# A change to a kernel

A Trainium2 kernel in raw Bass. Each change is traced through the code before it is run; then its result is given, and at the end why.

## The inputs

From the reference program:

~~~python
kernel_name = 'mk_perceiver_d2_seqx_r8_75a08e'
~~~

The reference program's inputs, by name, type and shape:

~~~text
x: float32 [8, 32, 256]
ctx_2048: float32 [8, 512, 256]
mask_BxS2_bk0: bool [8, 512]
L0_xattn_ln_w: float32 [256]
L0_xattn_ln_b: float32 [256]
L0_xattn_wq: float32 [2048, 256]
L0_xattn_wq_scale: float32 []
L0_xattn_q_in_scale: float32 [256]
L0_xattn_wqx: float32 [2048, 256]
L0_xattn_wqx_scale: float32 []
L0_xattn_qx_in_scale: float32 [256]
L0_xattn_wk: float32 [1024, 256]
L0_xattn_wk_scale: float32 []
L0_xattn_k_in_scale: float32 [256]
L0_xattn_wv: float32 [1024, 256]
L0_xattn_wv_scale: float32 []
L0_xattn_v_in_scale: float32 [256]
L0_xattn_w_kv_x: float32 [2048, 256]
L0_xattn_qln_w: float32 [128]
L0_xattn_qln_b: float32 [128]
L0_xattn_kln_w: float32 [128]
L0_xattn_kln_b: float32 [128]
L0_xattn_qxln_w: float32 [128]
L0_xattn_qxln_b: float32 [128]
L0_xattn_kxln_w: float32 [128]
L0_xattn_kxln_b: float32 [128]
L0_xattn_wproj: float32 [256, 4096]
L0_xattn_proj_w_scale: float32 []
L0_xattn_proj_in_scale: float32 []
L0_xattn_proj_smooth: float32 [4096]
L0_attn_Wxproj: float32 [129, 256]
L0_attn_Winproj: float32 [64, 256]
L0_attn_Woutproj: float32 [256, 64]
L0_attn_conv_w: float32 [256, 1, 4]
L0_attn_conv_b: float32 [256]
L0_attn_A_log: float32 [64]
L0_attn_D: float32 [256]
L0_ffn_Wr: float32 [256, 8]
L0_ffn_Wg: float32 [8, 256, 256]
L0_ffn_Wu: float32 [8, 256, 256]
L0_ffn_Wd: float32 [8, 256, 256]
L1_attn_Wq: float32 [256, 256]
L1_attn_Wk: float32 [256, 64]
L1_attn_Wv: float32 [256, 64]
L1_attn_Wo: float32 [256, 256]
L1_ffn_lut: float32 [16]
L1_ffn_gate_idx: int32 [688, 256]
L1_ffn_up_idx: int32 [688, 256]
L1_ffn_down_idx: int32 [256, 688]
~~~

## The kernel

This version passes the check below. Parts that the changes do not touch are left out, as marked.

~~~python
from contextlib import ExitStack
import concourse.bass as bass
from concourse import mybir
fp32 = mybir.dt.float32
fp32r = mybir.dt.float32r
bf16 = mybir.dt.bfloat16
u16 = mybir.dt.uint16
u8 = mybir.dt.uint8
i32 = mybir.dt.int32
ALU = mybir.AluOpType
ACT = mybir.ActivationFunctionType
AX = mybir.AxisListType.X
DS = bass.DynSlice
B, S, C, NK = 8, 32, 256, 512
T = B * S
TT, CT, KT = T // 128, C // 128, NK // 128
# ... lines 17 to 24 left out
INTER, IPAD = 688, 768
IT = IPAD // 128
LUTN = 16
NLUT = 3 * CT * IPAD
# ... lines 29 to 32 left out
for _name, _w in [("ln_w", CT), ("ln_b", CT), ("in_scale", 4 * CT), ("qln_w", 1), ("qln_b", 1), ("kln_w", 1),
                  ("kln_b", 1), ("qxln_w", 1), ("qxln_b", 1), ("kxln_w", 1), ("kxln_b", 1), ("smooth", 2 * NH),
                  ("conv_w", 4 * CT), ("conv_b", CT), ("ssm_d", CT), ("w_scale", 4), ("proj_w_scale", 1),
                  ("proj_in_scale", 1), ("lut", LUTN), ("a_log", 1)]:
    COL[_name] = slice(_n, _n + _w)
# ... lines 38 to 40 left out
for _name, _w in [("ident", 128), ("ones", 128), ("center", 128), ("mixed", S), ("cos", S), ("sin", S), ("iota", LUTN)]:
    CONST[_name] = slice(_n, _n + _w)
# ... lines 43 to 45 left out
WORDS = [
# ... lines 47 to 61 left out
    ("lutw", NLUT, LOOP, LATE, "xs"), ("luttmp", 3 * CT * IPAD, LOOP, LATE),
    ("idx", NLUT // 4, LOOP, LATE), ("low_bit", NLUT // 4, LOOP, LATE),
    ("keysT", CT * B * NK, TAIL, LATE), ("mask", 2 * TT * NK, TAIL, LATE),
    ("h", TT * C, TAIL, LATE), ("hT", CT * T, TAIL, LATE), ("maskraw", TT * NK // 4, TAIL, TAIL),
# ... lines 66 to 68 left out
    ("ffn", 2 * IT * T, LATE, LATE), ("rot", 2 * 512 + 2 * 2 * 128 + 2 * 256 + 2 * C, LATE, LATE),
# ... lines 70 to 96 left out
def build(nc, io, out):
    ctx = ExitStack()
    with ctx:
# ... lines 100 to 111 left out
        PS = ctx.enter_context(nc.psum_tensor("PS", [128, 4096], fp32))
# ... lines 113 to 127 left out
        def bank(n, *dims):
            v = PS[:, n * 512:(n + 1) * 512]
            if len(dims) == 2:
                return v[:, 0:dims[0] * dims[1]].rearrange("p (a b) -> p a b", a=dims[0])
            if len(dims) == 3:
                return v[:, 0:dims[0] * dims[1] * dims[2]].rearrange("p (a b c) -> p a b c", a=dims[0], b=dims[1])
            return v
# ... lines 135 to 155 left out
        lut_gap = small(LUTN // 2)
# ... lines 157 to 167 left out
        h, hT = buf("h", TT, C), buf("hT", CT, T)
# ... lines 169 to 199 left out
        lut_added = [sem("lut_added0"), sem("lut_added1"), sem("lut_added2")]
# ... lines 201 to 217 left out
        def stats(dve, step, n, srcs, k):
            for i, src in enumerate(srcs):
# ... lines 220 to 275 left out
        idx = buf("idx", 3, CT * IPAD, dtype=u8)
        lutt = buf("luttmp", 3, CT * IPAD)
        low_bit = buf("low_bit", 3, CT * IPAD, dtype=u8)
        idx_raw = buf("luttmp", 3, CT * IPAD, dtype=i32)
        lutw = buf("lutw", 3, CT * IPAD)
# ... lines 281 to 292 left out
        def keep_clock(n, nb):
            for _ in range(n):
                nc.tensor.matmul(bank(nb), busy[:, 0:128], busy, start=True, stop=True)
        def loop_pe(pe, turn, mix_core, scores_core):
# ... lines 297 to 380 left out
            def project_core(parts):
# ... lines 382 to 384 left out
                for part in parts:
                    pe.wait_ge(catc_ready, part + 1)
                    for i in range(4 * part, 4 * part + 4):
                        for j in range(TT):
                            last = nc.tensor.matmul(o[:, j, :], catc[:, i, j * 128:j * 128 + 128], wpc[:, i, :],
                                                    start=i == 0 and j == 0, stop=i == NH - 1, skip_group_check=True)
# ... lines 391 to 534 left out
        def leaf(act, k, m):
# ... lines 536 to 539 left out
            else:
                act.wait_ge(lut_added[m], 16 * (k - 1))
            nc.scalar.activation(lutt[:, m, :], low_bit[:, m, :], ACT.Identity, scale=lut_gap[:, k:k + 1],
                                 bias=col("lut", 2 * k)).then_inc(lut_leaf, 1)
        def term(dve, k, m):
            dve.wait_ge(lut_leaf, 3 * k + m + 1)
            nc.vector.scalar_tensor_tensor(lutt[:, m, :] if k else lutw[:, m, :], idx[:, m, :], float(2 * k),
                                           lutt[:, m, :], ALU.is_equal, ALU.mult).then_inc(lut_term, 1)
        def add_terms(pool, k):
            for m in range(3):
                pool.wait_ge(lut_term, 3 * k + m + 1)
                pool.dma_start(lutw[:, m, :], lutt[:, m, :], accum_op=ALU.add).then_inc(lut_added[m], 16)
# ... lines 552 to 566 left out
        def loop_dve(dve, self_step, quantize_core):
# ... lines 568 to 682 left out
            def quantize_values(p, hf):
                heads = slice(8 * hf, 8 * hf + 8)
# ... lines 685 to 732 left out
            quantize_heads(6, 4, slice(0, NH))
            dve.wait_ge(pctx, 16)
            for hf in range(2):
                heads = slice(8 * hf, 8 * hf + 8)
# ... lines 737 to 739 left out
            for hf in range(2):
                dve.wait_ge(v_full, 8 + hf)
                quantize_heads(7, 7 if hf else 3, slice(8 * hf, 8 * hf + 8))
# ... lines 743 to 745 left out
            dve.wait_ge(catx_ready, 9)
            nc.vector.memset(nt[:, 29:30], 0.0).then_inc(loop_over, 1)
        keysT_all, keys_all = buf("keysT", CT, B, NK), buf("keys", B, KT, C)
        o_ = [0]
        def ssm(*dims):
            n = 1
            for d in dims:
                n *= d
            view = buf("moe", *dims, skip=o_[0])
            o_[0] += n
            return view
        w_ssm, w_ssmo = buf("ssmw", CT, 4 * SSM), buf("ssmw", C, skip=4 * CT * SSM)[0:SSM, :]
        hpad, xc, diagD = buf("hpad", CT, B, S + 3), ssm(CT, T), ssm(CT, 128)
        sx, sy, sz, su, sa = (ssm(T)[0:SSM, :] for _ in range(5))
        wr = buf("ssmw", CT, NE, skip=4 * CT * SSM + C)
        assert o_[0] <= 2 * 2 * CT * T, o_
        wgu = [buf(name, 2, CT * C, skip=2 * k * CT * C) for name in ("gu_a", "gu_b") for k in range(2)]
        wdn = buf("down", NE, CT * C)
        wgu_lo = [buf(name, 2, CT * C, skip=2 * k * CT * C, dtype=fp32r) for name in ("gu_a", "gu_b") for k in range(2)]
        wgu_hi = [buf("gu_hi", 2, CT * C, skip=2 * k * CT * C, dtype=fp32r) for k in range(2)]
        hT_hi, hT_lo = buf("hT_hi", CT, T, dtype=fp32r), buf("hT_lo", CT, T, dtype=fp32r)
        hT_hi_ready, hT_split, gu_hi_ready, gu_split = (sem(n) for n in (
            "hT_hi_ready", "hT_split", "gu_hi_ready", "gu_split"))
        sg = [buf("moe", CT, T, skip=2 * k * CT * T) for k in range(2)]
        am = [buf("moe", CT, T, skip=(2 * k + 1) * CT * T) for k in range(2)]
        mask = buf("mask", TT, NK)
        negm = buf("mask", TT, NK, skip=TT * NK)
        mask_u8 = buf("maskraw", TT, NK, dtype=u8)
        mask_raw = buf("maskraw", TT, NK // 4, dtype=i32)
        pr = buf("probs", TT, NK)
        pT = buf("probs", TT, KT * 128, skip=TT * NK)
        r_ = [0]
        def rot(*dims):
            n = 1
            for d in dims:
                n *= d
            view = buf("rot", *dims, skip=r_[0])
            r_[0] += n
            return view
        wq_r, wk_r, wv_r, wo_r = rot(CT, 512), rot(2 * CT, 128), rot(CT, 256), rot(2, C)
        qr = buf("rotact", 4, T)
        kr, kt2 = buf("rotact", T, skip=2048), buf("rotact", T, skip=2304)
        vr = buf("rotact", TT, 256, skip=2560)
        rs_ = buf("probs", 32, 32)
        rp_ = buf("rotact", 32, 32, skip=3072)
        oT = buf("probs", 2, T, skip=1024)
        sgf, hm = buf("ffn", IT, T), buf("ffn", IT, T, skip=IT * T)
        ld_w = {n: sem("ld_" + n) for n in ("ssm", "keysT", "keys", "mask", "rot")}
        ld_e, ld_down = [sem(f"ld_experts{n}") for n in range(4)], sem("ld_down")
        x_ready, turned, hT_ready, diag_d, hpad_zero = (sem(n) for n in (
            "x_ready", "turned", "hT_ready", "diag_d", "hpad_zero"))
        ssm_p, conv_ready, ssm_x, soft_in, soft_out, decay, hm_ready, ssm_out_full = (sem(n) for n in (
            "ssm_p", "conv_ready", "ssm_x", "soft_in", "soft_out", "decay", "hm_ready", "ssm_out_full"))
        route_full, gap_ready, gap_exp, gu_full, silu_ready, act_ready, down_full, moe_added = (sem(n) for n in (
            "route_full", "gap_ready", "gap_exp", "gu_full", "silu_ready", "act_ready", "down_full", "moe_added"))
        mask_ready, sc_full, sc_shift, sc_exp, pt_full, pt_ready, read_full = (sem(n) for n in (
            "mask_ready", "sc_full", "sc_shift", "sc_exp", "pt_full", "pt_ready", "read_full"))
        qkv_full, rot_ready, v_ready, rsc_full, rsc_shift, rsc_exp, rp_ready, rmix_full, oT_ready, wo_full = (
            sem(n) for n in ("qkv_full", "rot_ready", "v_ready", "rsc_full", "rsc_shift", "rsc_exp", "rp_ready",
                             "rmix_full", "oT_ready", "wo_full"))
        ffn_full, ffn_silu, ffn_ready, ffn_out, stored = (sem(n) for n in (
            "ffn_full", "ffn_silu", "ffn_ready", "ffn_out", "stored"))
        oT_ready_act, pt_ready_act = sem("oT_ready_act"), sem("pt_ready_act")
        XC = {"proj": 1, "ssm": 2, "moe": 3, "read": 5, "rot": 7, "ffn": 9}
        ITEMS = [(e, (0, 1)) for e in range(NE - 2)] + [(e, (j,)) for j in range(TT) for e in (NE - 2, NE - 1)]
        def tokens(halves):
            return slice(128 * halves[0], 128 * halves[-1] + 128)
        def same_place(n):
# ... lines 814 to 823 stand in the diff
            sp.dma_start(w_ssm, io["ssm_in"]).then_inc(ld_w["ssm"], 16)
            sp.dma_start(w_ssmo, io["ssm_out"]).then_inc(ld_w["ssm"], 16)
            sp.dma_start(wr, io["router"]).then_inc(ld_w["ssm"], 16)
            sp.wait_ge(kx_full, 64)
            for e in range(4):
                sp.dma_start(wgu[e], io["gate_up"][e]).then_inc(ld_e[e], 16)
            sp.wait_ge(st_full, 32)
            sp.dma_start(wdn, io["down"]).then_inc(ld_down, 16)
            sp.wait_ge(loop_over, 3)
            for j in range(TT):
                for b4 in range(4):
                    sp.dma_start(mask_raw[32 * b4:32 * b4 + 32, j, :],
                                 io["mask"][4 * j + b4:4 * j + b4 + 1, :].broadcast_to([32, NK // 4])).then_inc(ld_w["mask"], 16)
            sp.wait_ge(proj_out, 2)
            for b in range(B):
                sp.dma_start(keysT_all[:, :, b, :], io["ctxT"][b]).then_inc(ld_w["keysT"], 16)
            for b in range(4):
                sp.dma_start(keys_all[:, b, :, :], io["ctx"][b]).then_inc(ld_w["keys"], 16)
            for e in range(4, NE):
                sp.wait_ge(gu_full, 2 * (e - 4) + 2)
                sp.dma_start(wgu[e - 4], io["gate_up"][e]).then_inc(ld_e[e - 4], 16)
                sp.dma_start(keys_all[:, e, :, :], io["ctx"][e]).then_inc(ld_w["keys"], 16)
            sp.wait_ge(x_ready, XC["moe"] + 1)
            sp.dma_start(wq_r, io["wq_rot"]).then_inc(ld_w["rot"], 16)
            sp.dma_start(wk_r.rearrange("p (a c) n -> p a c n", a=2), io["wk_rot"]).then_inc(ld_w["rot"], 16)
            sp.dma_start(wv_r, io["wv_rot"]).then_inc(ld_w["rot"], 16)
            sp.dma_start(wo_r, io["wo_rot"]).then_inc(ld_w["rot"], 16)
            for j in range(TT):
                sp.wait_ge(x_ready, XC["ffn"] + j)
                sp.dma_start(out[:, j, :], x[:, j, :]).then_inc(stored, 16)
            sp.wait_ge(stored, 16 * TT)
        def tail_pe(pe):
            def turn_norm(k, banks):
                for j in range(TT):
                    pe.wait_ge(ln_done, 2 * k + j)
                    for c in range(CT):
                        last = nc.tensor.transpose(bank(banks[j], CT, 128)[:, c, :], h[:, j, c * 128:c * 128 + 128], ident)
                    last.then_inc(turned, 1)
            keep_clock(14, 7)
            turn_norm(1, (1, 6))
            pe.wait_ge(ld_w["ssm"], 48)
            pe.wait_ge(hT_ready, 1)
            for i in (2, 0, 1):
                o = bank(2 + i // 2)[0:SSM, (i % 2) * T:(i % 2) * T + T]
                for c in range(CT):
                    last = nc.tensor.matmul(o, w_ssm[:, c, i * SSM:(i + 1) * SSM], hpad[:, c, :, 3:S + 3],
                                            start=c == 0, stop=c == CT - 1)
                if i != 0:
                    last.then_inc(ssm_p, 1)
            pe.wait_ge(conv_ready, 1)
            for c in range(CT):
                last = nc.tensor.matmul(bank(4)[0:SSM, 0:T], w_ssm[:, c, 3 * SSM:4 * SSM], xc[:, c, :],
                                        start=c == 0, stop=c == CT - 1)
            last.then_inc(ssm_x, 1)
            pe.wait_ge(diag_d, 1)
            o = bank(5, TT, C)
            for j in range(TT):
                for c in range(CT):
                    nc.tensor.matmul(o[:, j, c * 128:c * 128 + 128], xc[:, c, j * 128:j * 128 + 128],
                                     diagD[:, c, :], start=j == 0 and c == 0, stop=False, skip_group_check=True)
            pe.wait_ge(hm_ready, 1)
            for j in range(TT):
                last = nc.tensor.matmul(o[:, j, :], sz[:, j * 128:j * 128 + 128], w_ssmo, start=False, stop=True,
                                        skip_group_check=True)
            last.then_inc(ssm_out_full, 1)
            keep_clock(11, 6)
            turn_norm(2, (6, 3))
            pe.wait_ge(hT_ready, 2)
            o = bank(7, TT, NE)
            for j in range(TT):
                for c in range(CT):
                    last = nc.tensor.matmul(o[:, j, :], hT[:, c, j * 128:j * 128 + 128], wr[:, c, :],
                                            start=c == 0, stop=c == CT - 1)
            last.then_inc(route_full, 1)
            def gate_up(n):
# ... lines 899 to 907 left out
                for i in range(2):
                    o = bank(gate_bank(n) + i, CT, T)
                    for m in range(CT):
                        for c in range(CT):
                            w = slice(c * C + m * 128, c * C + m * 128 + 128)
                            if not split:
                                last = nc.tensor.matmul(o[:, m, t], wgu[e % 4][:, i, w], hT[:, c, t], start=c == 0,
# ... lines 915 to 946 left out
            down(8)
            down(9)
            def turn_half(k, j):
                pe.wait_ge(ln_done, 2 * k + j)
                for c in range(CT):
                    last = nc.tensor.transpose(bank(TURNED[k, j], CT, 128)[:, c, :], h[:, j, c * 128:c * 128 + 128], ident)
                last.then_inc(turned, 1)
            def read_scores(j):
                pe.wait_ge(hT_ready, 3 + j)
                for c in range(CT):
                    for b in range(4 * j, 4 * j + 4):
                        q0 = 32 * (b % 4)
                        last = nc.tensor.matmul(bank(SCORED[j])[q0:q0 + 32, :], hT[:, c, b * S:b * S + S], keysT_all[:, c, b, :],
                                                start=c == 0, stop=c == CT - 1, skip_group_check=True)
                last.then_inc(sc_full, 1)
            def turn_probs(j):
                pe.wait_ge(sc_exp, j + 1)
                for t in range(KT):
                    last = nc.tensor.transpose(bank(PROBED[j], KT, 128)[:, t, :], pr[:, j, t * 128:t * 128 + 128], ident)
                last.then_inc(pt_full, 1)
            def read_mix(j):
                pe.wait_ge(pt_ready_act, j + 1)
                for t in range(KT):
                    for b in range(4 * j, 4 * j + 4):
                        q0 = 32 * (b % 4)
                        last = nc.tensor.matmul(bank(READ[j])[q0:q0 + 32, 0:C], pT[:, j, t * 128 + q0:t * 128 + q0 + 32],
                                                keys_all[:, b, t, :], start=t == 0, stop=t == KT - 1,
                                                skip_group_check=True)
                last.then_inc(read_full, 1)
            turn_half(3, 0)
            pe.wait_ge(ld_w["keysT"], 16 * B)
            read_scores(0)
            turn_half(3, 1)
            read_scores(1)
            turn_probs(0)
            pe.wait_ge(ld_w["keys"], 16 * B)
            pe.wait_ge(moe_added, 11)
            read_mix(0)
            turn_probs(1)
            read_mix(1)
            def rotary_inputs(j):
                t = slice(128 * j, 128 * j + 128)
                pe.wait_ge(hT_ready, 5 + j)
                for a in range(2):
                    for c in range(CT):
                        last = nc.tensor.matmul(bank(KEYED[j], 4, 128)[:, a, :], wk_r[:, a * CT + c, :], hT[:, c, t],
                                                start=c == 0, stop=c == CT - 1)
                last.then_inc(qkv_full, 1)
                for a in range(4):
                    for c in range(CT):
                        last = nc.tensor.matmul(bank(ASKED[j], 4, 128)[:, a, :], wq_r[:, c, a * 128:(a + 1) * 128],
                                                hT[:, c, t], start=c == 0, stop=c == CT - 1)
                last.then_inc(qkv_full, 1)
                for c in range(CT):
                    last = nc.tensor.matmul(bank(VALUED[j])[:, 0:256], hT[:, c, t], wv_r[:, c, :],
                                            start=c == 0, stop=c == CT - 1)
                last.then_inc(qkv_full, 1)
            def rotary_scores(j):
                pe.wait_ge(rot_ready, j + 1)
                if j:
                    pe.wait_ge(rsc_shift, 1)
                for g in range(4):
                    for b in range(4 * j, 4 * j + 4):
                        q0 = 32 * (b % 4)
                        last = nc.tensor.matmul(bank(4 + g)[q0:q0 + 32, 0:128],
                                                kr[32 * g:32 * g + 32, b * S:b * S + S],
                                                qr[32 * g:32 * g + 32, :, b * S:b * S + S], start=True, stop=True)
# ... lines 1014 to 1020 stand in the diff
                    for g in range(4):
                        for a in range(2):
                            last = nc.tensor.matmul(bank(MIXED[j][b4])[32 * g:32 * g + 32, 0:64],
                                                    vr[q0:q0 + 32, j, 128 * a + 32 * g:128 * a + 32 * g + 32],
                                                    rpv[q0:q0 + 32, g, j, a], start=a == 0, stop=a == 1)
                last.then_inc(rmix_full, 1)
            def rotary_out(j):
                pe.wait_ge(oT_ready_act, j + 1)
                for h2 in range(2):
                    last = nc.tensor.matmul(bank(PROJECTED[j])[:, 0:C], oT[:, h2, j * 128:j * 128 + 128], wo_r[:, h2, :],
                                            start=h2 == 0, stop=h2 == 1)
                last.then_inc(wo_full, 1)
            turn_half(4, 0)
            pe.wait_ge(sc_shift, 2)
            pe.wait_ge(ld_w["rot"], 64)
            rotary_inputs(0)
            turn_half(4, 1)
# ... lines 1038 to 1078 stand in the diff
                last = nc.scalar.activation(diagD[:, c, :], ident, ACT.Copy, scale=col("ssm_d", c))
            last.then_inc(diag_d, 1)
            act_rstd(act, step, TT, 7)
            step(nc.scalar.activation(negA[0:SSM, :], col("a_log")[0:SSM, :], ACT.Exp))
            step(nc.scalar.activation(negA[0:SSM, :], negA[0:SSM, :], ACT.Copy, scale=-1.0))
            act.wait_ge(ssm_p, 1)
            step(nc.scalar.activation(sy, bank(3)[0:SSM, 0:T], ACT.Abs))
            step(nc.scalar.activation(sy, sy, ACT.Exp, scale=-1.0))
            nc.scalar.activation(sy, sy, ACT.Ln, bias=ones[0:SSM, 0:1]).then_inc(soft_out, 1)
            act.wait_ge(soft_in, 1)
            nc.scalar.activation(sa, sx, ACT.Exp, scale=negA[0:SSM, :]).then_inc(decay, 1)
            def hi_of_experts(e):
                act.wait_ge(ld_e[e % 4], 16 * (e // 4 + 1))
                if e > 1:
                    act.wait_ge(gu_full, 2 * e - 2)
                nc.scalar.activation(wgu_hi[e % 2], wgu[e % 4], ACT.Copy).then_inc(gu_hi_ready, 1)
            hi_of_experts(0)
            hi_of_experts(1)
            act_rstd(act, step, TT, 8)
            act.wait_ge(hT_ready, 2)
            nc.scalar.activation(hT_hi, hT, ACT.Copy).then_inc(hT_hi_ready, 1)
            act.wait_ge(gap_ready, 1)
            nc.scalar.activation(gate2[:, 0, :], gate2[:, 1, :], ACT.Exp).then_inc(gap_exp, 1)
            def silu(n):
                k, t = n % 2, tokens(ITEMS[n][1])
                act.wait_ge(gu_full, 2 * n + 1)
                if n > 1:
                    act.wait_ge(act_ready, same_place(n) + 1)
                nc.scalar.activation(sg[k][:, :, t], bank(gate_bank(n), CT, T)[:, :, t], ACT.Silu).then_inc(silu_ready, 1)
            nc.scalar.preload_act_table(ACT.Silu)
            for n in range(len(ITEMS)):
                silu(n)
                if n + 2 < NE - 2:
                    hi_of_experts(n + 2)
                if 1 <= n <= 3:
                    leaf(act, LUTN // 2 - 1, n - 1)
            nc.scalar.preload_act_table_set("natural_log_exp_and_others")
            def half_rstd(k, j):
                act.wait_ge(ln_var, 2 * k + 4 + j)
                step(nc.scalar.activation(rs0[:, j:j + 1], mv[:, j, 1:2], ACT.Ln, bias=eps))
                nc.scalar.activation(rs0[:, j:j + 1], rs0[:, j:j + 1], ACT.Exp, scale=-0.5).then_inc(ln_rstd, 1)
            def read_exponentials(j):
                act.wait_ge(sc_shift, j + 1)
                nc.scalar.activation(pr[:, j, :], pr[:, j, :], ACT.Exp, bias=amax[:, j:j + 1],
                                     accum_out=asum[:, j:j + 1]).then_inc(sc_exp, 1)
            def copy_probs(j):
                act.wait_ge(pt_full, j + 1)
                nc.scalar.activation(pT[:, j, :], bank(PROBED[j]), ACT.Copy).then_inc(pt_ready_act, 1)
            def copy_values(j):
                act.wait_ge(qkv_full, 3 * j + 3)
                nc.scalar.activation(vr[:, j, :], bank(VALUED[j])[:, 0:256], ACT.Copy).then_inc(v_ready, 1)
            def rotary_exponentials(j):
                act.wait_ge(rsc_shift, j + 1)
                r = rs_[:, 16 * j:16 * j + 16, :]
                nc.scalar.activation(r, r, ACT.Exp, scale=0.25).then_inc(rsc_exp, 1)
            def turn_heads(j):
                act.wait_ge(rmix_full, j + 1)
                for b4 in range(4):
                    last = nc.scalar.copy(oT[:, :, 128 * j + 32 * b4:128 * j + 32 * b4 + 32], bank(MIXED[j][b4], 8, 2, S)[:, 0])
                last.then_inc(oT_ready_act, 1)
            half_rstd(3, 0)
            half_rstd(3, 1)
            read_exponentials(0)
            copy_probs(0)
            read_exponentials(1)
            copy_probs(1)
            half_rstd(4, 0)
            half_rstd(4, 1)
# ... lines 1147 to 1164 stand in the diff
            pool.wait_ge(proj_out, 2)
            pool.wait_ge(gu_full, 3)
            step(nc.gpsimd.tensor_copy(mask, mask_u8))
            nc.gpsimd.tensor_scalar(negm, mask, -1.0, 1e30, ALU.add, ALU.mult).then_inc(mask_ready, 1)
            add_terms(pool, LUT_STEPS + 1)
        def tail_dve(dve, step):
            def norm(k):
                dve.wait_ge(x_ready, k)
                stats(dve, step, TT, [x[:, j, :] for j in range(TT)], 6 + k)
                for j in range(TT):
                    nc.vector.tensor_scalar(h[:, j, :], x[:, j, :], mv[:, j, 0:1], rs[:, j:j + 1],
                                            ALU.subtract, ALU.mult).then_inc(ln_done, 1)
            def read_turned(k, banks):
                for j in range(TT):
                    dve.wait_ge(turned, 2 * k - 1 + j)
                    last = nc.vector.tensor_copy(hT[:, :, j * 128:j * 128 + 128], bank(banks[j], CT, 128))
                last.then_inc(hT_ready, 1)
            nc.vector.memset(hpad[:, :, :, 0:3], 0.0).then_inc(hpad_zero, 1)
            dve.wait_ge(proj_out, 2)
            nc.vector.scalar_tensor_tensor(x[:, 1, :], bank(1)[:, 0:C], pscale, x[:, 1, :], ALU.mult, ALU.add)\
                .then_inc(x_ready, 1)
            norm(1)
            dve.wait_ge(loop_over, 3)
            dve.wait_ge(hpad_zero, 1)
            for j in range(TT):
                dve.wait_ge(turned, j + 1)
                o = bank((1, 6)[j], CT, 128)
                for c in range(CT):
                    last = nc.vector.tensor_copy(hpad[:, c, 4 * j:4 * j + 4, 3:S + 3],
                                                 o[:, c, :].rearrange("p (b s) -> p b s", b=4))
            last.then_inc(hT_ready, 1)
            dve.wait_ge(hT_ready, 1)
            xcv = xc.rearrange("p c (b s) -> p c b s", b=B)
            dt = bank(3)[0:SSM, 0:T]
            for c in range(CT):
                last = nc.vector.tensor_scalar(xcv[:, c], hpad[:, c, :, 0:S], col("conv_w", 4 * c), col("conv_b", c),
                                               ALU.mult, ALU.add)
            step(last)
            for k in range(1, 4):
                for c in range(CT):
                    last = nc.vector.scalar_tensor_tensor(xcv[:, c], hpad[:, c, :, k:S + k], col("conv_w", 4 * c + k),
                                                          xcv[:, c], ALU.mult, ALU.add)
                if k < 3:
                    step(last)
            last.then_inc(conv_ready, 1)
            dve.wait_ge(soft_out, 1)
            nc.vector.scalar_tensor_tensor(sx, dt, 0.0, sy, ALU.max, ALU.add).then_inc(soft_in, 1)
            dve.wait_ge(soft_in, 1)
            dve.wait_ge(ssm_p, 2)
            step(nc.vector.tensor_tensor(su, sx, bank(2)[0:SSM, 0:T], ALU.mult))
            dve.wait_ge(ssm_x, 1)
            step(nc.vector.tensor_tensor(su, su, bank(4)[0:SSM, 0:T], ALU.mult))
            dve.wait_ge(decay, 1)
            step(nc.vector.memset(sa.rearrange("p (b s) -> p b s", b=B)[:, :, 0:1], 0.0))
            step(nc.vector.tensor_tensor_scan(sy, sa, su, 0.0, ALU.mult, ALU.add))
            nc.vector.tensor_tensor(sz, sy, bank(2)[0:SSM, T:2 * T], ALU.mult).then_inc(hm_ready, 1)
            def lo_of_experts(e):
                dve.wait_ge(gu_hi_ready, e + 1)
                nc.vector.tensor_tensor(wgu_lo[e % 4], wgu[e % 4], wgu_hi[e % 2], ALU.subtract).then_inc(gu_split, 1)
            lo_of_experts(0)
            dve.wait_ge(ssm_out_full, 1)
            nc.vector.tensor_tensor(x, x, bank(5, TT, C), ALU.add).then_inc(x_ready, 1)
            norm(2)
            read_turned(2, (6, 3))
            dve.wait_ge(hT_hi_ready, 1)
            nc.vector.tensor_tensor(hT_lo, hT, hT_hi, ALU.subtract).then_inc(hT_split, 1)
            lo_of_experts(1)
            dve.wait_ge(route_full, 1)
# ... lines 1233 to 1283 left out
            def read_half(k, j):
                dve.wait_ge(turned, 2 * k - 1 + j)
                nc.vector.tensor_copy(hT[:, :, 128 * j:128 * j + 128], bank(TURNED[k, j], CT, 128)).then_inc(hT_ready, 1)
# ... lines 1287 to 1311 left out
            add_expert(9)
            dve.wait_ge(moe_added, 11)
            nc.vector.memset(nt[:, 29:30], 0.0).then_inc(x_ready, 1)
            read_half(3, 0)
            half_stats(3, 1)
            half_normal(3, 1)
            def masked_scores(j):
                dve.wait_ge(sc_full, j + 1)
                step(nc.vector.scalar_tensor_tensor(pr[:, j, :], bank(SCORED[j]), C ** -0.5, negm[:, j, :], ALU.mult, ALU.add))
            def read_maxima(j):
                nc.vector.tensor_reduce(amax[:, j:j + 1], pr[:, j, :], AX, ALU.max, negate=True).then_inc(sc_shift, 1)
            def read_weights(j):
                dve.wait_ge(sc_exp, j + 1)
                step(nc.vector.reciprocal(asum[:, j:j + 1], asum[:, j:j + 1]))
                step(nc.vector.tensor_tensor(asum[:, j:j + 1], asum[:, j:j + 1], attends[:, j:j + 1], ALU.mult))
            def add_read(j):
                dve.wait_ge(read_full, j + 1)
                nc.vector.scalar_tensor_tensor(x[:, j, :], bank(READ[j])[:, 0:C], asum[:, j:j + 1], x[:, j, :],
                                               ALU.mult, ALU.add).then_inc(x_ready, 1)
            masked_scores(0)
            read_half(3, 1)
            read_maxima(0)
            masked_scores(1)
            read_maxima(1)
            read_weights(0)
            add_read(0)
            half_stats(4, 0)
            read_weights(1)
            half_normal(4, 0)
            read_half(4, 0)
            add_read(1)
            half_stats(4, 1)
            half_normal(4, 1)
            def rotate_keys(j):
                t = slice(128 * j, 128 * j + 128)
                dve.wait_ge(qkv_full, 3 * j + 1)
                k1, k2 = (v[:, t].rearrange("p (b s) -> p b s", b=4) for v in (kr, kt2))
                o1, o2 = (bank(KEYED[j], 4, 4, S)[:, a] for a in range(2))
                cos, sin = (const(name).unsqueeze(1).broadcast_to([128, 4, S]) for name in ("cos", "sin"))
                nc.vector.tensor_tensor(k1, o1, cos, ALU.mult)
                step(nc.vector.tensor_tensor(k2, o2, sin, ALU.mult))
                nc.vector.tensor_tensor(kr[:, t], kr[:, t], kt2[:, t], ALU.add)
            def rotate_queries(j):
                t = slice(128 * j, 128 * j + 128)
                mixed = const("mixed").unsqueeze(1).broadcast_to([128, 4, S])
                dve.wait_ge(qkv_full, 3 * j + 2)
                for a in range(4):
                    last = nc.vector.tensor_tensor(qr[:, a, t].rearrange("p (b s) -> p b s", b=4),
                                                   bank(ASKED[j], 4, 4, S)[:, a], mixed, ALU.mult)
                last.then_inc(rot_ready, 1)
            def rotary_shift(j):
                m = slice(16 * j, 16 * j + 16)
                dve.wait_ge(rsc_full, j + 1)
                src = PS[:, 2048:4096].rearrange("p (g q) -> p g q", g=4)[:, :, 0:128]
                step(nc.vector.transpose(rs_[:, m, :].rearrange("p (g a) q -> p g (a q)", g=4), src))
                step(nc.vector.tensor_reduce(amax[:, m], rs_[:, m, :], AX, ALU.max))
                nc.vector.tensor_tensor(rs_[:, m, :], rs_[:, m, :], amax[:, m].unsqueeze(2).broadcast_to([128, 16, 32]),
                                        ALU.subtract).then_inc(rsc_shift, 1)
            def rotary_sums(j):
                m = slice(16 * j, 16 * j + 16)
                dve.wait_ge(rsc_exp, j + 1)
                step(nc.vector.tensor_reduce(asum[:, m], rs_[:, m, :], AX, ALU.add))
                step(nc.vector.reciprocal(asum[:, m], asum[:, m]))
            def rotary_weights(j):
                m = slice(16 * j, 16 * j + 16)
                step(nc.vector.tensor_tensor(rp_[:, m, :], rs_[:, m, :], asum[:, m].unsqueeze(2)
                                             .broadcast_to([128, 16, 32]), ALU.mult))
                nc.vector.transpose(rs_[:, m, :], rp_[:, m, :]).then_inc(rp_ready, 1)
# ... lines 1380 to 1392 stand in the diff
            half_stats(5, 0)
            rotary_sums(1)
            half_normal(5, 0)
            rotary_weights(1)
# ... lines 1397 to 1412 stand in the diff
        block = ctx.enter_context(nc.Block())
        @block.sync
        def _(sp):
            sp.dma_start(x, io["x"]).then_inc(ld_x, 16)
            sp.dma_start(vec, io["vectors"]).then_inc(ld_const, 16)
            sp.dma_start(consts, io["consts"]).then_inc(ld_const, 16)
            sp.dma_start(wch[0], io["chunks"][0]).then_inc(ld_chunk[0], 16)
            sp.dma_start(wkn, io["wk_nat"]).then_inc(ld_wkn, 16)
            sp.dma_start(wkT, io["wkT"]).then_inc(ld_wkT, 16)
            sp.dma_start(wch[1], io["chunks"][1]).then_inc(ld_chunk[1], 16)
            for n in range(2, NCH):
                sp.wait_ge(proj_full, 4 * (n - 1))
                sp.dma_start(wch[n % 2], io["chunks"][n]).then_inc(ld_chunk[n % 2], 16)
                if n == 3:
                    for b in range(2):
                        sp.dma_start(ctxT[b], io["ctxT"][b]).then_inc(ld_ctxT[b], 16)
                        sp.dma_start(keysr[b], io["ctx"][b]).then_inc(ld_ctx[b], 16)
                    sp.dma_start(wvT, io["wvT"]).then_inc(ld_wvT, 16)
            sp.wait_ge(ring_full, RING_AT["scores3"] + 1)
            sp.dma_start(wpc, io["wproj"][:, 0:NH, :]).then_inc(ld_wpc, 16)
            sp.wait_ge(ring_full, RING_AT["mix4"] + 4)
            for m in range(3):
                sp.dma_start(idx_raw[:, m, :], io["idx"][:, m, :]).then_inc(ld_idx[m], 16)
            def load_ctxT(b, k):
                sp.wait_ge(st_full, 4 * b - 4)
                sp.dma_start(ctxT[k], io["ctxT"][DS(b, 1)].rearrange("o p c n -> (o p) c n")).then_inc(ld_ctxT[k], 16)
            def load_ctx(b, k):
                sp.wait_ge(pctx, 2 * b - 2)
                sp.dma_start(keysr[k], io["ctx"][DS(b, 1)].rearrange("o p c n -> (o p) c n")).then_inc(ld_ctx[k], 16)
            load_ctxT(2, 0)
            load_ctxT(3, 1)
            for i in range(1, 3):
                load_ctx(2 * i, 0)
                load_ctxT(2 * i + 2, 0)
                load_ctx(2 * i + 1, 1)
                load_ctxT(2 * i + 3, 1)
                if i == 1:
                    sp.dma_start(wpx, io["wproj"][:, NH:2 * NH, :]).then_inc(ld_wpx, 16)
            load_ctx(6, 0)
            load_ctx(7, 1)
            tail_sync(sp)
        @block.tensor
        def _(pe):
            def ring(name, i=0):
                u = RING_AT[name] + i
                if u >= 4:
                    who = RING_OWNER[u - 4]
                    pe.wait_ge(ring_read[who], reads(who, u - 3))
                return 4 + u % 4
            pe.wait_ge(ld_const, 32)
            keep_clock(14, 0)
            pe.wait_ge(ln_done, 1)
            o = bank(ring("lnT"), CT, T)
            for i in range(4):
                j, c = i // CT, i % CT
                last = nc.tensor.transpose(o[:, c, j * 128:j * 128 + 128], raw[0][:, j, c * 128:c * 128 + 128], ident)
            last.then_inc(ring_full, 4)
            keep_clock(5, 0)
            def project(n):
                pe.wait_ge(xs_ready, SCALED.index(VARIANT[n]) + 1)
                pe.wait_ge(ld_chunk[n % 2], 16 * (n // 2 + 1))
                for q in range(4):
                    j, hf = q // 2, q % 2
                    if n:
                        pe.wait_ge(proj_read, 4 * n - 3 + q)
                    for c in range(CT):
                        last = nc.tensor.matmul(bank(q), xs[:, VARIANT[n], c, j * 128:j * 128 + 128],
                                                wch[n % 2][:, c, hf * 512:hf * 512 + 512],
# ... lines 1481 to 1556 left out
        def _(act):
            step = Steps(act, act_step)
            nc.scalar.preload_act_table_set("natural_log_exp_and_others")
# ... lines 1560 to 1776 left out
def kernel(**inputs):
# ... lines 1778 to 1795 left out
    cols += [np.broadcast_to(a["L1_ffn_lut"].reshape(1, LUTN), (128, LUTN))]
# ... lines 1797 to 1805 left out
    consts = np.ascontiguousarray(np.concatenate([
        np.eye(128), np.ones((128, 128)), np.eye(128) - 1.0 / D, mixed, cos, sin,
        np.broadcast_to(np.arange(LUTN)[None, :], (128, LUTN))], 1).astype(f32))
# ... lines 1809 to 1821 left out
    pad = np.full((C, IPAD - INTER), LUTN, np.int32)
# ... lines 1823 to 1825 left out
    idx = np.stack([tiles(t).reshape(128, CT * IPAD) for t in idx], 1)
# ... lines 1827 to 1854 left out
~~~

## The check

Each version is built for the chip and then run in the instruction-level simulator with its race detector on. The run must end, and the outputs must be finite and agree with the reference within bounds. A version can fail by a data race, a semaphore race, a deadlock, NaN or inf, wrong values, a read of memory that it has not written, or a refusal by the build. The simulator fills memory that was never written with NaN and refuses most reads of bytes that still belong to an earlier tile.

## Change 1, to the kernel above

~~~diff
--- before.py
+++ after.py
@@ -814,10 +814,10 @@
             return n - 2 if n < 8 else n - 4
         def gate_bank(n):
             return {8: 6, 9: 0}.get(n, 2 * (n % 2))
-        TURNED = {(3, 0): 2, (3, 1): 3, (4, 0): 4, (4, 1): 5, (5, 0): 1, (5, 1): 5}
+        TURNED = {(3, 0): 2, (3, 1): 3, (4, 0): 4, (4, 1): 5, (5, 0): 1, (5, 1): 1}
         SCORED, PROBED, READ, KEYED, ASKED, VALUED = (6, 7), (0, 1), (2, 3), (6, 1), (7, 2), (0, 3)
         MIXED, PROJECTED = ((0, 1, 2, 3), (4, 5, 6, 7)), (0, 4)
-        HIDDEN, SUMMED = ((2, 3, 6, 7), (0, 1, 4, 5)), (2, 3)
+        HIDDEN, SUMMED = ((2, 3, 6, 7), (0, 4, 2, 3)), (5, 6)
         FFN_PARTS = ((0, 4), (4, 6))
         def tail_sync(sp):
             sp.wait_ge(st_full, 28)
@@ -1014,7 +1014,7 @@
                 last.then_inc(rsc_full, 1)
             def rotary_mix(j):
                 rpv = rs_.rearrange("p (j g h a) q -> p g j a h q", g=4, j=TT, h=2)
-                pe.wait_ge(v_ready, TT)
+                pe.wait_ge(v_ready, j + 1)
                 pe.wait_ge(rp_ready, j + 1)
                 for b4 in range(4):
                     q0 = 32 * b4
@@ -1038,41 +1038,50 @@
             rotary_scores(0)
             rotary_inputs(1)
             rotary_scores(1)
-            keep_clock(7, 1)
             rotary_mix(0)
+            keep_clock(2, 1)
             rotary_out(0)
-            keep_clock(7, 2)
+            keep_clock(8, 2)
+            turn_half(5, 0)
+            def ffn_in(j, p, m):
+                t = slice(128 * j, 128 * j + 128)
+                i0, i1 = FFN_PARTS[p]
+                o = bank(HIDDEN[j][2 * p + m], 4, 128)
+                for i in range(i0, i1):
+                    for c in range(CT):
+                        w0 = c * IPAD + i * 128
+                        last = nc.tensor.matmul(o[:, i - i0, :], lutw[:, m, w0:w0 + 128], hT[:, c, t],
+                                                start=c == 0, stop=c == CT - 1)
+                last.then_inc(ffn_full, 1)
+            def ffn_down(j, p):
+                i0, i1 = FFN_PARTS[p]
+                pe.wait_ge(ffn_ready, 2 * j + p + 1)
+                for i in range(i0, i1):
+                    last = nc.tensor.matmul(bank(SUMMED[j])[:, 0:C], hm[:, i, j * 128:j * 128 + 128],
+                                            lutw[:, 2, i * C:(i + 1) * C], start=i == 0, stop=i == IT - 1,
+                                            skip_group_check=True)
+                if p == 1:
+                    last.then_inc(ffn_out, 1)
             rotary_mix(1)
-            def ffn_in(j):
-                t = slice(128 * j, 128 * j + 128)
-                pe.wait_ge(hT_ready, 7 + j)
-                for p, (i0, i1) in enumerate(FFN_PARTS):
-                    for m in range(2):
-                        o = bank(HIDDEN[j][2 * p + m], 4, 128)
-                        for i in range(i0, i1):
-                            for c in range(CT):
-                                w0 = c * IPAD + i * 128
-                                last = nc.tensor.matmul(o[:, i - i0, :], lutw[:, m, w0:w0 + 128], hT[:, c, t],
-                                                        start=c == 0, stop=c == CT - 1)
-                        last.then_inc(ffn_full, 1)
-            def ffn_down(j):
-                for i in range(IT):
-                    if i in (0, 4):
-                        pe.wait_ge(ffn_ready, 2 * j + i // 4 + 1)
-                    last = nc.tensor.matmul(bank(SUMMED[j])[:, 0:C], hm[:, i, j * 128:j * 128 + 128],
-                                            lutw[:, 2, i * C:(i + 1) * C], start=i == 0, stop=i == IT - 1)
-                last.then_inc(ffn_out, 1)
-            turn_half(5, 0)
-            rotary_out(1)
-            pe.wait_ge(rsc_shift, 2)
             for m in range(2):
                 pe.wait_ge(lut_added[m], 16 * (LUTN // 2 - 1))
-            ffn_in(0)
+            pe.wait_ge(hT_ready, 7)
+            ffn_in(0, 0, 0)
+            rotary_out(1)
+            ffn_in(0, 0, 1)
+            ffn_in(0, 1, 0)
+            ffn_in(0, 1, 1)
+            pe.wait_ge(lut_added[2], 16 * (LUTN // 2 - 1))
+            ffn_down(0, 0)
             turn_half(5, 1)
-            ffn_in(1)
-            pe.wait_ge(lut_added[2], 16 * (LUTN // 2 - 1))
-            ffn_down(0)
-            ffn_down(1)
+            ffn_down(0, 1)
+            pe.wait_ge(hT_ready, 8)
+            ffn_in(1, 0, 0)
+            ffn_in(1, 0, 1)
+            ffn_in(1, 1, 0)
+            ffn_in(1, 1, 1)
+            ffn_down(1, 0)
+            ffn_down(1, 1)
         def tail_act(act, step):
             act.wait_ge(loop_over, 3)
             for c in range(CT):
@@ -1147,18 +1156,24 @@
             copy_values(0)
             rotary_exponentials(0)
             copy_values(1)
+            turn_heads(0)
             rotary_exponentials(1)
-            turn_heads(0)
             half_rstd(5, 0)
             turn_heads(1)
+            def ffn_silus(j, p):
+                t = slice(128 * j, 128 * j + 128)
+                i0, i1 = FFN_PARTS[p]
+                act.wait_ge(ffn_full, 4 * j + 2 * p + 1)
+                nc.scalar.activation(sgf[:, i0:i1, t], bank(HIDDEN[j][2 * p], 4, 128)[:, 0:i1 - i0, :], ACT.Silu)\
+                    .then_inc(ffn_silu, 1)
+            nc.scalar.preload_act_table(ACT.Silu)
+            ffn_silus(0, 0)
+            nc.scalar.preload_act_table_set("natural_log_exp_and_others")
             half_rstd(5, 1)
             nc.scalar.preload_act_table(ACT.Silu)
-            for j in range(TT):
-                t = slice(128 * j, 128 * j + 128)
-                for p, (i0, i1) in enumerate(FFN_PARTS):
-                    act.wait_ge(ffn_full, 4 * j + 2 * p + 1)
-                    nc.scalar.activation(sgf[:, i0:i1, t], bank(HIDDEN[j][2 * p], 4, 128)[:, 0:i1 - i0, :], ACT.Silu)\
-                        .then_inc(ffn_silu, 1)
+            ffn_silus(0, 1)
+            ffn_silus(1, 0)
+            ffn_silus(1, 1)
         def tail_pool(pool, step):
             add_terms(pool, LUT_STEPS)
             pool.wait_ge(ld_w["mask"], 16 * B)
@@ -1380,13 +1395,21 @@
             def add_rotary(j):
                 dve.wait_ge(wo_full, j + 1)
                 nc.vector.tensor_tensor(x[:, j, :], x[:, j, :], bank(PROJECTED[j])[:, 0:C], ALU.add).then_inc(x_ready, 1)
+            def ffn_products(j, p):
+                t = slice(128 * j, 128 * j + 128)
+                i0, i1 = FFN_PARTS[p]
+                dve.wait_ge(ffn_silu, 2 * j + p + 1)
+                dve.wait_ge(ffn_full, 4 * j + 2 * p + 2)
+                nc.vector.tensor_tensor(hm[:, i0:i1, t], sgf[:, i0:i1, t],
+                                        bank(HIDDEN[j][2 * p + 1], 4, 128)[:, 0:i1 - i0, :], ALU.mult)\
+                    .then_inc(ffn_ready, 1)
             rotate_keys(0)
             read_half(4, 1)
             rotate_queries(0)
             rotary_shift(0)
             rotate_keys(1)
+            rotary_sums(0)
             rotate_queries(1)
-            rotary_sums(0)
             rotary_weights(0)
             rotary_shift(1)
             add_rotary(0)
@@ -1397,16 +1420,12 @@
             read_half(5, 0)
             add_rotary(1)
             half_stats(5, 1)
+            ffn_products(0, 0)
             half_normal(5, 1)
             read_half(5, 1)
-            for j in range(TT):
-                t = slice(128 * j, 128 * j + 128)
-                for p, (i0, i1) in enumerate(FFN_PARTS):
-                    dve.wait_ge(ffn_silu, 2 * j + p + 1)
-                    dve.wait_ge(ffn_full, 4 * j + 2 * p + 2)
-                    nc.vector.tensor_tensor(hm[:, i0:i1, t], sgf[:, i0:i1, t],
-                                            bank(HIDDEN[j][2 * p + 1], 4, 128)[:, 0:i1 - i0, :], ALU.mult)\
-                        .then_inc(ffn_ready, 1)
+            ffn_products(0, 1)
+            ffn_products(1, 0)
+            ffn_products(1, 1)
             for j in range(TT):
                 dve.wait_ge(ffn_out, j + 1)
                 nc.vector.tensor_tensor(x[:, j, :], x[:, j, :], bank(SUMMED[j])[:, 0:C], ALU.add).then_inc(x_ready, 1)
~~~

### Trace

**Step 1. The hunks in order.**
- Bank tables: `TURNED[5,1]` goes from 5 to 1. `HIDDEN[1]` becomes banks 0, 4, 2, 3. `SUMMED` becomes 5, 6.
- `rotary_mix`: the wait on `v_ready` falls from `TT` (2) to `j + 1`.
- PE tail: `keep_clock(7, 1)` before `rotary_mix(0)` goes. `keep_clock(2, 1)` appears after it, and `keep_clock(8, 2)` follows `rotary_out(0)`. `turn_half(5, 0)` moves before `rotary_mix(1)`. The ffn is split by part and interleaved, and `pe.wait_ge(rsc_shift, 2)` is removed.
- ACT tail: `turn_heads(0)` moves before `rotary_exponentials(1)`. `ffn_silus(0, 0)` moves before `half_rstd(5, 1)`, with table preloads around it.
- DVE tail: `ffn_products` is defined, `rotary_sums(0)` moves before `rotate_queries(1)`, and `ffn_products(0, 0)` moves before `half_normal(5, 1)`.

**Step 2. Bank 1 in the turns of norm 5.** `turn_half(5, 0)` writes bank 1. Its last earlier reader outside the PE is ACT's `turn_heads(0)`, and PE has passed `oT_ready_act` >= 1 in `rotary_out(0)`, so that read is over. `turn_half(5, 1)` writes bank 1 again. Its reader, `read_half(5, 0)`, raises `hT_ready` to 7, and PE waits for 7 before `ffn_in(0, 0, 0)`. Reuse is ordered by `pe.wait_ge(hT_ready, 7)`.

**Step 3. `v_ready` in `rotary_mix(0)`.** Does a threshold of 1 suffice? For the SBUF operand it does: j = 0 reads `vr[q0:q0 + 32, 0, ...]`, written by `copy_values(0)`. The old threshold of 2 also covered something else. `VALUED` is (0, 3), so `copy_values(1)` reads `bank(3)[:, 0:256]`. `MIXED[0]` is (0, 1, 2, 3), so with b4 = 3 `rotary_mix(0)` writes `bank(3)[32g:32g+32, 0:64]`.

Does another wait order the two? PE has passed `rot_ready` >= 2 and `rsc_shift` >= 1 in `rotary_scores(1)`, both from DVE. `rp_ready` >= 1 comes from `rotary_weights(0)`, after `rotary_sums(0)` waited for `rsc_exp` >= 1. On ACT the order is `copy_values(0)`, `rotary_exponentials(0)` (which raises `rsc_exp` to 1), then `copy_values(1)`. So `rsc_exp` = 1 comes before `copy_values(1)`, and nothing PE waits on comes after that copy. The matmul write of bank 3 and the ACT read of bank 3 are unordered. The PSUM page of the Trainium skill names a TensorE write against a ScalarE read in one bank and quadrant as a collision, and the columns 0:64 overlap as well. This is a race.

**Step 4. `keep_clock(2, 1)` after `rotary_mix(0)`.** The signature is `keep_clock(n, nb)`, and its body is `nc.tensor.matmul(bank(nb), busy[:, 0:128], busy, start=True, stop=True)`. So two matmuls overwrite bank 1 from column 0. The full width of `busy` is in left-out lines, but any width starts at column 0 on 128 partitions.

With b4 = 1, `rotary_mix(0)` has just left its result in bank 1, columns 0:64. Its last matmul raises `rmix_full` to 1. ACT's `turn_heads(0)` waits for that value and then reads `bank(MIXED[0][1], 8, 2, S)[:, 0]`, which is bank 1, into `oT`.

Is there a PE wait between `rotary_mix(0)` and `keep_clock(2, 1)`? The lines are adjacent. The first wait on ACT's read is `pe.wait_ge(oT_ready_act, j + 1)` inside `rotary_out(0)`, after the clock matmuls. TensorE keeps matmuls in program order, so the clock writes follow the mix writes, and nothing holds them until ACT has copied. On hardware the mixed heads of batch 1 may be lost. This pair is unordered on every schedule.

**Step 5. The other clock matmuls.** `keep_clock(8, 2)` writes bank 2 after `rotary_out(0)` has waited for `oT_ready_act` >= 1, which `turn_heads(0)` raises on its last copy. Bank 2 is free by then, since `ASKED[1]` = 2 was read before `rot_ready` = 2. This one closes.

**Step 6. Other banks.** `rotary_mix(1)` writes banks 4 to 7. The scores there are read by `rotary_shift(1)`, which precedes `rotary_weights(1)` on DVE's data chain, and the `rp_ready` >= 2 wait covers it; the removed `rsc_shift` wait is therefore implied. `ffn_in(0, 0, 0)` writes bank 2, free as in step 5. `ffn_in(0, 0, 1)` writes bank 3 after `rotary_out(0)`, and banks 6 and 7 follow `rotary_out(1)`, which waits for `oT_ready_act` >= 2. `ffn_down(0, *)` accumulates in bank 5, read last by `turn_heads(1)` under the same wait.

For j = 1, banks 0 and 4 were read by `add_rotary`, which comes before `hT_ready` = 8 through the norm. Banks 2 and 3 were read by `ffn_silus(0, 0)` and `ffn_products(0, 0)`, before `ffn_ready` reached 1. Bank 6 (`SUMMED[1]`) was read by `ffn_silus(0, 1)` before `ffn_ready` = 2. All of these have their waits.

**Step 7. Deadlock.** `turn_half(5, 0)` needs `ln_done` 10, hence ACT's `half_rstd(5, 0)` and DVE's `rotary_sums(1)`, which needs `rsc_exp` 2. ACT reaches `rotary_exponentials(1)` after `turn_heads(0)`, which needs only `rmix_full` 1. Then `rotary_weights(1)` frees `rotary_mix(1)` and `turn_heads(1)`. `ffn_in(0, 0, 0)` needs `hT_ready` 7, given by `read_half(5, 0)`.

`ffn_silus(0, 0)` needs `ffn_full` 1. `rotary_out(1)` gives `wo_full` 2 for `add_rotary(1)`. `ffn_products(0, 0)` needs `ffn_full` 2 and `ffn_silu` 1. ACT's `half_rstd(5, 1)` follows, then `ln_done` 11, `turn_half(5, 1)`, `read_half(5, 1)` and `ffn_products(0, 1)`, which frees `ffn_down(0, 1)`. The chain is acyclic.

**Step 8. Semaphore counts.** `ffn_full` rises in the order (0,0,0), (0,0,1), (0,1,0), (0,1,1), matching `4 * j + 2 * p + 1` and `+ 2`. `ffn_ready` rises 1 to 4 on DVE, and `ffn_down` waits `2 * j + p + 1`. Each of these semaphores has one incrementing engine, so no count can be met by another's increment.

**Step 9. Weighing.** Two unordered PSUM pairs stand: bank 1 between `keep_clock(2, 1)` and `turn_heads(0)`, and bank 3 between `rotary_mix(0)` and `copy_values(1)`. Neither has an ordering wait on any schedule. The race detector is expected to report one of them before any value is compared; wrong values would only be their consequence. The forecast is a data race in PSUM.

Verdict before the run: it fails with a data race (chance of passing: 3 in 100).

### Result

The version failed with a data race.

~~~text
PsumBankConflict: PSUM bank conflict (core 0): PE WRITE(PS) and the earlier Activation READ(PS) both use PSUM bank 3, partitions 0-31, and nothing orders them: the earlier instruction is Activation instruction #527 and engine PE is only synchronized with Activation instructions through #526.
Prior Instruction I-3073 : ACT Activation wait:S[qkv_full]>=6 out=[dt.float32@rotact_dt.float32_set+2816:[[4096, 128], [1, 256]]] in=[dt.float32@PS_set+1536:[[4096, 128], [1, 256]], 0, 1, 0] func=ActivationFunctionType.Copy  update:S[v_ready]++1
Current Instruction I-2036 :  PE Matmult out=[dt.float32@PS_set+1536:[[4096, 32], [1, 64]]] in=[dt.float32@probs_dt.float32_set+196608:[[2048, 32], [64, 2], [1, 32]], dt.float32@rotact_dt.float32_set+395776:[[4096, 32], [1, 32]]] start_tensor_calc=True stop_tensor_calc=False tile_size=(32, 32) tile_position=(96, 0) 
~~~

## Trying a fix

Step 3 found it: Activation instruction #527, the bank 3 read that raises `v_ready`, is `copy_values(1)`, and the PE write comes from `rotary_mix(0)`. The wait must count both copies. Step 4's pair on bank 1 needs mending too: `keep_clock(2, 1)` has to precede the mix.

~~~diff
--- before.py
+++ after.py
@@ -1015,5 +1015,5 @@
             def rotary_mix(j):
                 rpv = rs_.rearrange("p (j g h a) q -> p g j a h q", g=4, j=TT, h=2)
-                pe.wait_ge(v_ready, j + 1)
+                pe.wait_ge(v_ready, TT)
                 pe.wait_ge(rp_ready, j + 1)
                 for b4 in range(4):
@@ -1039,6 +1039,6 @@
             rotary_inputs(1)
             rotary_scores(1)
+            keep_clock(2, 1)
             rotary_mix(0)
-            keep_clock(2, 1)
             rotary_out(0)
             keep_clock(8, 2)
~~~

Waiting for `v_ready` = 2 orders the bank 3 read first. It cannot deadlock: `copy_values(1)` needs `qkv_full` 6 and no later PE work. The clock matmuls now run where bank 1 is free, since `rotate_keys(1)` read it before `rot_ready` 2, and `rotary_mix(0)` overwrites their values. No count changes. The remaining risk lies in the interleaved ffn, whose bank waits close in steps 6 to 8, and in left-out lines. Chance of passing: 88 in 100.

The patched version passed the check.

The run confirms that the patched version passes; it was not run on a chip. The patch cures the bank 3 fault by taking back one line, so the first mix no longer overlaps `copy_values(1)`. No run tested the `keep_clock(2, 1)` hunk alone, so its need rests on the code; placing the call after `rotary_out(0)` would also be ordered. `rotary_mix(0)` overwrites columns 0:64 of the clock's values, the ones `turn_heads(0)` reads.

## Why change 1 failed

Two engines must be ordered on one PSUM bank and quadrant, whichever bytes they touch; the rule is in the message and in the PSUM page of the Trainium skill. Before the change, the wait for `TT` copies supplied that order as well as the data in `vr`.

On a chip an overlap would raise PSUM_COLLISION by that page. The write also covers columns 0:64 of values not yet copied, so it could corrupt them. Chip timing is not run.

The trace in hindsight. The forecast was right. Step 3 decided it: it asked what else the old threshold had ordered, and the message settles that pair.

Step 4 names a second fault, which rests on the code: the message does not name that pair, and the patched version, which moves `keep_clock(2, 1)` before `rotary_mix(0)`, does not have it. In the first kernel `keep_clock(7, 1)` stood at that same place, where bank 1 held no result waiting for ACT. Step 4 touched the left-out width of `busy`, but did not depend on it.

To carry over. When a semaphore threshold is lowered because the operand needs less, check which PSUM banks the following matmuls write, and whether the higher count also ordered another engine's last read or write of such a bank. For a clock-keeping matmul that is moved, check which engine may still read or write its bank, and whether a result there is still unread.
